# A change to a kernel

A Trainium2 kernel in raw Bass. Each change is traced through the code before it is run; then its result is given, and at the end why.

## The inputs

From the reference program:

~~~python
kernel_name = 'mk_lm_tower_d1_tok_ids4096_r4_ae824a'
~~~

The reference program's inputs, by name, type and shape:

~~~text
x: int32 [4, 1024]
mask_BS_i1_0: int32 [4, 1024]
mask_BS_i0_1: int32 [4, 1024]
L0_tok_weight: float32 [8000, 1024]
L0_tok_lora_A_cl: float32 [8000, 128]
L0_tok_lora_B_cl: float32 [128, 1024]
L0_tok_lora_A_lm: float32 [8000, 128]
L0_tok_lora_B_lm: float32 [128, 1024]
L0_tok_lora_A_cl_prime: float32 [8000, 128]
L0_tok_lora_B_cl_prime: float32 [128, 1024]
L0_attn_Wq: float32 [1024, 1024]
L0_attn_Wk: float32 [256, 1024]
L0_attn_Wv: float32 [256, 1024]
L0_attn_Wo: float32 [1024, 1024]
L0_ffn_up: float32 [16, 64, 256]
L0_ffn_down: float32 [16, 256, 64]
L0_ffn_perm: int32 [1024]
~~~

## The kernel

This version passes the check below. Parts that the changes do not touch are left out, as marked.

~~~python
import concourse.bass as bass
from concourse import mybir
from contextlib import ExitStack
F32 = mybir.dt.float32
F32R = mybir.dt.float32r
I32 = mybir.dt.int32
ALU = mybir.AluOpType
ACT = mybir.ActivationFunctionType
AX_X = mybir.AxisListType.X
P = 128
B, S, D = 4, 1024, 1024
V, R = 8000, 128
NH, NKV = 32, 8
HD = D // NH
GQ = NH // NKV
T = S // P
KT = D // P
H = S // 2
FH, FD, FM = 16, 64, 256
MT = 2 + NKV
SCALE = float(HD) ** -0.5
EPS = 1e-5
NEG = -3.0e38
C_B, C_V, C_M, C_O, C_U, NCHUNK = 0, 4, 6, 16, 24, 28
# ... lines 25 to 27 left out
PIECES = [(qt, kh, j) for qt in range(T) for kh in range(qt // 4 + 1) for j in range(GQ)]
NPIECE = len(PIECES)
FIRST = 4 * GQ
USES = [("P", k) for k in range(FIRST + 2)] + [("T", 0)] + [("P", k) for k in range(FIRST + 2, NPIECE)] + [("T", 1)]
# ... lines 32 to 37 stand in the diff
    q0 = max(H * qh, P * kt)
    return q0, H * (qh + 1) - q0
def uses_of(n):
    first = sum(SPREAD[:n])
    return list(range(first, first + SPREAD[n]))
def piece_width(k):
    qt, kh, _ = PIECES[k]
# ... lines 45 to 47 left out
def program(nc, ids, mask1, mask0, table_w, table_a1, table_a23, chunks, down, cos, sin, perm_up, perm_down, out):
    with ExitStack() as ctx:
        def sb(name, shape, dt=F32):
            return ctx.enter_context(nc.sbuf_tensor(name, shape, dt))
        def sem(name):
            return ctx.enter_context(nc.semaphore(name))
        qk_dram = nc.dram_tensor("qk_dram", (2, MT * P, S), F32, kind="Internal").ap()
        y_dram = nc.dram_tensor("y_dram", (2 * D, S), F32, kind="Internal").ap()
        z_dram = nc.dram_tensor("z_dram", (D, S), F32, kind="Internal").ap()
        m_dram = nc.dram_tensor("m_dram", (2, 2, 2, FIRST, P), F32, kind="Internal").ap()
        h = sb("h", [P, T, D])
        x_hi = sb("x_hi", [P, KT, S], F32R)
        x_lo = sb("x_lo", [P, KT, S], F32R)
        ring = sb("ring", [P, 8, 1024], F32R)
        kst = sb("kst", [P, 2, S], F32R)
        work = sb("work", [P, 3, GQ, H])
        v_all = sb("v_all", [P, T, NKV * HD])
        vg = sb("vg", [P, 2, T, HD])
# ... lines 66 to 76 stand in the diff
        stats = sb("stats", [P, T, 2, 6])
        mv = sb("mv", [P, T, 2])
        ve = sb("ve", [P, T])
        sd = sb("sd", [P, T])
        rstd = sb("rstd", [P, T])
        nwt = sb("nwt", [P, T])
        mx = sb("mx", [P, 2, GQ, T, 3])
        negm = sb("negm", [P, 2, 2, FIRST])
        m_hi = sb("m_hi", [FIRST, 2, P], F32R)
# ... lines 86 to 118 stand in the diff
        raw_in = [sem(f"raw_in{u}") for u in range(2)]
# ... lines 120 to 126 stand in the diff
        emb_ps = sem("emb_ps")
        h_set = sem("h_set")
        st_set = sem("st_set")
        mv_set = sem("mv_set")
        ln_ve = sem("ln_ve")
        ln_sd = sem("ln_sd")
        ln_nw = sem("ln_nw")
        y_set = sem("y_set")
        y_ps = sem("y_ps")
        y_hi = sem("y_hi")
        y_lo = sem("y_lo")
        v_ps = sem("v_ps")
        v_set = sem("v_set")
# ... lines 140 to 163 left out
        o_hi = sem("o_hi")
        o_lo = sem("o_lo")
        op_ps = sem("op_ps")
# ... lines 167 to 179 stand in the diff
        f_set = sem("f_set")
        stored = sem("stored")
        gate_pool = sem("gate_pool")
# ... lines 183 to 186 left out
        block = ctx.enter_context(nc.Block())
        @block.sync
        def _(sp):
# ... lines 190 to 197 stand in the diff
                sp.dma_start(raw[:, u, :], chunks[bass.ds(c, 1), :, :].rearrange("o p n -> (o p) n")).then_inc(raw_in[u], 16)
            def load_group(b, g, u, x):
                cols = slice(H * x, H * x + H)
                for row, half in ((0, 0), (1, 1), (2, 0)):
                    sp.dma_start(f32(ring[HD * row:HD * row + HD, 4 * u:4 * u + GQ, cols]),
                                 qk_dram[half, bass.ds((2 + g) * P, P), cols].rearrange("(j d) n -> d j n", d=HD)).then_inc(qk_in[u][x], 16)
# ... lines 204 to 206 left out
            def max_rows(gi, u, x):
                gate(mx_rd, gi * NUSE + USES.index(("T", x)) + 3)
                sp.dma_start(m_dram[0, u, x, :, :], f32(m_hi[:, x, :])).then_inc(m_st, 16)
                sp.dma_start(m_dram[1, u, x, :, :], f32(m_lo[:, x, :])).then_inc(m_st, 16)
                gate(m_st, (gi * 2 + x + 1) * 32)
# ... lines 212 to 221 stand in the diff
                        gate(p_lo, (b * MT + m) * 2 + hf + 3)
                        for x, src in ((0, r_hi), (1, r_lo)):
                            sp.dma_start(qk_dram[x, bass.ds(m * P, P), H * hf:H * hf + H], f32(src[:, hf, :])).then_inc(p_out[hf], 16)
                with sp.Fori(0, 3) as mm:
# ... lines 226 to 243 left out
                def group(g, u, ahead=True):
                    gi = b * NKV + g
                    max_rows(gi + 1, 1 - u, 0)
                    if ahead:
                        gate(st_ps, gi * NSTEP + 8)
                        load_group(b, g + 2, u, 0)
                        gate(st_ps, gi * NSTEP + NSTEP)
                        load_group(b, g + 2, u, 1)
                    max_rows(gi + 1, 1 - u, 1)
                with sp.Fori(0, 3) as gg:
# ... lines 254 to 263 stand in the diff
                with sp.Fori(0, T) as t:
                    gate(y_lo, (b * 2 + 1) * T + t + 3)
# ... lines 266 to 271 stand in the diff
                for x in range(4):
                    cols = slice(2 * P * x, 2 * P * x + 2 * P)
                    sp.dma_start(z_sb[:, :, cols], z_dram[:, cols].rearrange("(k p) n -> p k n", p=P)).then_inc(z_in[x], 16)
                with sp.Fori(0, T) as t:
# ... lines 276 to 282 stand in the diff
            pool.sem_inc(p_lo, 2)
            pool.sem_inc(o_lo, 2)
            pool.memset(ident[:], 0.0).then_inc(consts, 1)
# ... lines 286 to 292 left out
            pool.wait_ge(idx_ok, 1)
            def gate(s, value):
                pool.wait_ge(s, value)
                pool.sem_inc(gate_pool, 1)
# ... lines 297 to 317 stand in the diff
                def rotated_lo(m, hf):
                    gate(p_hi, (b * MT + m) * 2 + hf + 1)
                    pool.tensor_tensor(r_lo[:, hf, :], r_cos[:, hf, :], f32(r_hi[:, hf, :]), ALU.subtract).then_inc(p_lo, 1)
# ... lines 321 to 330 left out
                def group(g, u, first=False, last=False):
                    gi = b * NKV + g
                    for n in range(NSTEP):
                        if n in DIAG:
                            gate(e_set, gi * NSTEP + n + 2)
                            pool.affine_select(out=work[:, n % 3, :, 0:P], in_=work[:, n % 3, :, 0:P], compare_op=ALU.is_ge,
                                               fill=0.0, base=0, pattern=[[0, GQ], [1, P]], channel_multiplier=-1).then_inc(e_mask, 1)
                        if n == 2 and not first:
                            split_attn(g - 1, 1)
                        if n == 3 and not last:
                            if not first:
                                gate(o_ps, gi * 2)
# ... lines 343 to 348 stand in the diff
                    col = x_lo[:, bass.ds(g, 1), H * qh:H * qh + H].rearrange("p o n -> p (o n)")
                    src = x_hi[:, bass.ds(g, 1), H * qh:H * qh + H].rearrange("p o n -> p (o n)")
                    pool.tensor_tensor(col, attn[:, qh, :], f32(src), ALU.subtract).then_inc(o_lo, 1)
                gate(v_set, (b + 1) * T + 4)
                values(0, 0)
                group(0, 0, first=True)
                with pool.Fori(0, 3) as gg:
                    group(gg * 2 + 1, 1)
# ... lines 357 to 384 stand in the diff
            act.sem_inc(e_set, 1)
            act.sem_inc(gel_set, 2)
            def gate(s, value):
                act.wait_ge(s, value)
                act.sem_inc(gate_act, 1)
# ... lines 390 to 418 stand in the diff
                    act.activation(r_hi[:, hf, :], r_cos[:, hf, :], ACT.Copy).then_inc(p_hi, 1)
                with act.Fori(0, MT // 2 - 1) as mm:
                    for u in range(2):
                        rotated_hi(mm * 2 + u, 0)
                        gate(p_ps, (b * MT + mm * 2 + u + 1) * 2)
                        split_hi(b, mm + 4, 2 + u, u)
                        rotated_hi(mm * 2 + u, 1)
# ... lines 426 to 432 stand in the diff
                        act.wait_ge(st_ps, gi * NSTEP + n + 1)
                        act.activation(work[:, n % 3, :, 0:w], ps[:, 0:GQ, 0:w], ACT.Exp, scale=SCALE).then_inc(e_set, 1)
                        if n == 1 and not first:
# ... lines 436 to 441 stand in the diff
                                   attn[:, qh, :], ACT.Copy).then_inc(o_hi, 1)
                group(0, first=True)
# ... lines 444 to 465 stand in the diff
            dve.sem_inc(h_set, 2)
            dve.sem_inc(y_lo, 2)
            dve.sem_inc(p_out[0], 32)
            dve.sem_inc(p_out[1], 32)
            dve.sem_inc(mx_rd, 2)
# ... lines 471 to 474 left out
            def gate(s, value):
                dve.wait_ge(s, value)
                dve.sem_inc(gate_dve, 1)
            chain = [0]
            def link(ins):
# ... lines 480 to 548 stand in the diff
                    gate(p_ps, r + 1)
                    bank = ps[:, 2 * u + hf, :]
                    v.tensor_tensor(r_sin[:, hf, :], bank, sin_sb[:, H * hf:H * hf + H], ALU.mult).then_inc(p_sin, 1)
                    v.tensor_tensor(r_cos[:, hf, :], bank, cos_sb[:, H * hf:H * hf + H], ALU.mult).then_inc(p_cos, 1)
# ... lines 553 to 602 left out
                def group(g, u, first=False, last=False):
                    for n in range(NSTEP):
                        todo = [] if last else uses_of(n)
                        for k in todo[:2]:
                            maximum(g + 1, 1 - u, k)
                        if n == 1 and not first:
                            normalise_attn(g - 1, 1)
                        if n == 3 + LAG:
                            normalise_attn(g, 0)
                        for k in todo[2:]:
                            maximum(g + 1, 1 - u, k)
                group(0, 0, first=True)
                with dve.Fori(0, 3) as gg:
                    group(gg * 2 + 1, 1)
# ... lines 617 to 634 stand in the diff
                        gate(z_out[u], (b * (FH // 4) + pp // 2) * 16)
                    gate(dn_ps, b * (FH // 2) + pp + 1)
                    v.tensor_copy(d_out[:, u, :], ps[:, 4 + 2 * u:6 + 2 * u, :].rearrange("p a n -> p (a n)")).then_inc(dn_set, 1)
                with dve.Fori(0, T // 2) as tt:
                    for u in range(2):
# ... lines 640 to 646 stand in the diff
            def gate(s, value):
                pe.wait_ge(s, value)
                pe.sem_inc(gate_pe, 1)
# ... lines 650 to 704 stand in the diff
                    terms = [(l, rr) for k in range(KT) for l, rr in halves(
                        hi(2 + u)[:, P * k:P * k + P], lo(2 + u)[:, P * k:P * k + P],
                        x_hi[:, k, H * hf:H * hf + H], x_lo[:, k, H * hf:H * hf + H])]
                    for k, (l, rr) in enumerate(terms):
                        last = mm_(ps[:, 2 * u + hf, :], l, rr, start=k == 0, stop=k == len(terms) - 1)
# ... lines 710 to 775 left out
                def group(g, u, own, half, first=False, last=False):
                    for n in range(NSTEP):
                        todo = shares([] if last else uses_of(n), 4)
                        def maxima(k):
                            for x in todo[k]:
                                maximum(g + 1, 1 - u, x, half)
                        maxima(0)
                        scores(g, u, n, own)
                        before = (g, u, n - LAG) if n >= LAG else (g - 1, 1 - u, NSTEP + n - LAG)
                        maxima(1)
                        if n >= LAG or not first:
                            weighted(*before, False)
                            maxima(2)
                            weighted(*before, True)
                        else:
                            maxima(2)
                        maxima(3)
                group(0, 0, 0, 0, first=True)
                with pe.Fori(0, 3) as gg:
                    group(gg * 2 + 1, 1, gg, gg + 1)
                    group(gg * 2 + 2, 0, gg + 1, gg + 1)
                group(7, 1, 3, 4, last=True)
                for n in range(NSTEP - LAG, NSTEP):
# ... lines 799 to 832 stand in the diff
                    for hf in range(2):
                        for m in range(2):
                            for e in range(2):
                                w0 = ((2 * pp + e) * 2 + m) * FD
                                last = mm_(ps[FD * e:FD * e + FD, 4 + 2 * (pp % 2) + hf, :], down_sb[:, w0:w0 + FD],
# ... lines 838 to 862 left out
    wv = a["L0_attn_Wv"].T.reshape(2, 4, P, 256).transpose(0, 2, 1, 3).reshape(2, P, 1024)
# ... lines 864 to 870 left out
    inv = (np.float32(1.0) / np.float32(10000.0) ** (np.arange(0, HD, 2, dtype=np.float32) / np.float32(HD))).astype(np.float32)
    ang = np.outer(np.arange(S, dtype=np.float32), inv).astype(np.float32)
    cos = np.tile(np.repeat(np.cos(ang).T, 2, 0), (4, 1)).astype(np.float32)
    sin = (np.tile(np.repeat(np.sin(ang).T, 2, 0), (4, 1)) * np.tile(np.array([[1.0], [-1.0]]), (64, 1))).astype(np.float32)
    perm = a["L0_ffn_perm"].astype(np.int32) if a["L0_ffn_perm"].dtype != np.int32 else a["L0_ffn_perm"]
    perm_up = np.tile(perm.reshape(FH, FD), (1, 2)).T
    perm_down = perm.reshape(FH // 2, P).T
# ... lines 878 to 893 left out
~~~

## The check

Each version is built for the chip and then run in the instruction-level simulator with its race detector on. The run must end, and the outputs must be finite and agree with the reference within bounds. A version can fail by a data race, a semaphore race, a deadlock, NaN or inf, wrong values, a read of memory that it has not written, or a refusal by the build. The simulator fills memory that was never written with NaN and refuses most reads of bytes that still belong to an earlier tile. The race detector takes semaphore waits and drains, with what follows from them, as order. Queue order serves between TensorE's matmuls and transposes, except in the row-tile case below; on another engine it does not order a compute instruction's write after an earlier compute instruction's read, whatever the distance. It also counts as data races, when nothing orders them, two engines on one PSUM bank and 32-partition quadrant, reads included; two matmuls from different row tiles of one tiling mode into one bank and quadrant; and two Pool instructions in which different Q7 cores both read or both write the same 16 partitions, the cores being counted from each operand's start partition. A wait on an engine's compute instruction covers its earlier compute instructions. Most reads of SBUF or PSUM bytes last written under another tensor's name are refused, padding included.

## Change 1, to the kernel above

~~~diff
--- before.py
+++ after.py
@@ -32,6 +32,8 @@
 NUSE = len(USES)
 SPREAD = [6, 4, 3, 2, 5, 5, 5, 5, 5, 4, 3, 3]
 START = [[], []] + [list(range(NUSE * n // 6, NUSE * (n + 1) // 6)) for n in range(6)]
+V_BANKS = [0, 1, 4, 5]
+V_TURNS = {0: T - 2, 3: T - 1}
 LAG = 2
 def step_range(n):
     qh, kt = STEPS[n]
@@ -66,11 +68,11 @@
         raw = sb("raw", [P, 2, 1024])
         cos_sb = sb("cos_sb", [P, S])
         sin_sb = sb("sin_sb", [P, S])
-        a_rows = sb("a_rows", [P, 2, 3 * R])
         attn = sb("attn", [P, 2, H])
+        r_hi = sb("r_hi", [P, 2, H], F32R)
         rden = sb("rden", [P, H // HD, HD])
+        a_own = sb("a_own", [P, 2, 3 * R], F32R)
         rcol = sb("rcol", [P, H // HD, 1])
-        r_hi = sb("r_hi", [P, 2, H], F32R)
         ident = sb("ident", [P, P])
         causal = sb("causal", [P, P])
         ones = sb("ones", [P, HD])
@@ -86,33 +88,43 @@
         m_lo = sb("m_lo", [FIRST, 2, P], F32R)
         idx_raw = sb("idx_raw", [P, 3, B * T], I32)
         idx_neg = sb("idx_neg", [P, 3, B * T], I32)
-        idx_all = sb("idx_all", [P, B * T, 3], I32)
-        idx_now = sb("idx_now", [P, 2, 3], I32)
+        idx_all = sb("idx_all", [P, 3, B * T + T // 2], I32)
+        w_now = sb("w_now", [P, T], I32)
+        a_now = sb("a_now", [P, 2, 2, T // 2], I32)
         pu = sb("pu", [P, FH], I32)
-        pu_now = sb("pu_now", [P, 2, 1], I32)
         pd = sb("pd", [P, FH // 2], I32)
-        pd_now = sb("pd_now", [P, 2, 1], I32)
         ps = ctx.enter_context(nc.psum_tensor("ps", [P, 8, 512], F32))
         r_lo = attn[:].bitcast(F32R)
+        attn_flat = attn[:].rearrange("p u n -> p (u n)")
+        a_rows = [attn_flat[:, 0:3 * R], attn_flat[:, 3 * R:6 * R], rden[:].rearrange("p c i -> p (c i)")[:, 0:3 * R],
+                  vg[:].rearrange("p u t n -> p (u t n)")[:, 0:3 * R]]
+        a_t = [a_own[:], r_hi[:].rearrange("p u n -> p (u n)")[:, 0:6 * R].rearrange("p (x n) -> p x n", x=2)]
         flat = work[:].rearrange("p a j n -> p (a j n)")
-        w_rows = flat[:, 0:2048].rearrange("p (u n) -> p u n", u=2)
         y = flat[:, 2048:4096].rearrange("p (u n) -> p u n", u=2)
         r_cos = flat[:, 0:1024].rearrange("p (u n) -> p u n", u=2)
         r_sin = flat[:, 1024:2048].rearrange("p (u n) -> p u n", u=2)
         r_swap = flat[:, 2048:3072].rearrange("p (u n) -> p u n", u=2)
         gel = flat[:, 0:4096].rearrange("p (a m n) -> p a m n", a=4, m=2)
         d_out = flat[:, 4096:6144].rearrange("p (u n) -> p u n", u=2)
-        kflat = kst[:].rearrange("p u n -> p (u n)")
-        a_t = kflat[:, 0:1536].rearrange("p (u x n) -> p u x n", u=2, x=2)
+        b_w = ring[:, 0:6, :].rearrange("p a n -> p (a n)").rearrange("p (c x n) -> p c x n", c=4, x=2)
         down_sb = v_all[:].rearrange("p t n -> p (t n)")
         z_sb = x_hi[:].bitcast(F32)
         def hi(s):
             return ring[:, 2 * s, :]
         def lo(s):
             return ring[:, 2 * s + 1, :]
+        def slot(c):
+            if c < C_V:
+                return b_w[:, c, 0, :], b_w[:, c, 1, :], 768
+            if c == C_V + 1:
+                return kst[:, 0, :], kst[:, 1, :], 1024
+            s = {C_V: 3, C_M: 2, C_M + 1: 3}[c]
+            return hi(s), lo(s), 1024
         def f32(ap):
             return ap.bitcast(F32)
         loaded = sem("loaded")
+        tables_in = sem("tables_in")
+        pu_set = sem("pu_set")
         consts = sem("consts")
         idx_ok = sem("idx_ok")
         prep = sem("prep")
@@ -120,7 +132,8 @@
         w_hi = sem("w_hi")
         w_lo = sem("w_lo")
         idx_cp = sem("idx_cp")
-        gathered = [sem(f"gathered{u}") for u in range(2)]
+        w_in = [sem(f"w_in{u}") for u in range(4)]
+        a_in = [sem(f"a_in{u}") for u in range(4)]
         at_ps = sem("at_ps")
         at_hi = sem("at_hi")
         at_lo = sem("at_lo")
@@ -167,13 +180,11 @@
         op_set = sem("op_set")
         y_out = sem("y_out")
         down_in = sem("down_in")
-        pu_cp = sem("pu_cp")
-        t_in = [sem(f"t_in{u}") for u in range(2)]
+        t_in = [sem(f"t_in{u}") for u in range(4)]
         up_ps = sem("up_ps")
         gel_set = sem("gel_set")
         dn_ps = sem("dn_ps")
         dn_set = sem("dn_set")
-        pd_cp = sem("pd_cp")
         z_out = [sem(f"z_out{u}") for u in range(2)]
         z_in = [sem(f"z_in{x}") for x in range(4)]
         f_ps = sem("f_ps")
@@ -190,8 +201,8 @@
             def gate(s, value):
                 sp.wait_ge(s, value)
                 sp.sem_inc(gate_sp, 1)
-            for dst, src in ((idx_raw[:, 0, :], ids), (idx_raw[:, 1, :], mask1), (idx_raw[:, 2, :], mask0),
-                             (cos_sb[:], cos), (sin_sb[:], sin), (pu[:], perm_up), (pd[:], perm_down)):
+            sp.sem_inc(stored, 16 * T)
+            for dst, src in ((idx_raw[:, 0, :], ids), (idx_raw[:, 1, :], mask1), (idx_raw[:, 2, :], mask0)):
                 sp.dma_start(dst, src).then_inc(loaded, 16)
             def load_chunk(b, c, u):
                 gate(w_lo, b * NCHUNK + c + 1)
@@ -212,10 +223,13 @@
                 for half in range(2):
                     sp.dma_start(f32(ring[96 + half:97 + half, 4 * u:4 * u + GQ, H * x:H * x + H]),
                                  m_dram[half, u, x, :, :].rearrange("(o j t) n -> o j (t n)", o=1, j=GQ)).then_inc(m_in[x], 16)
+            for c in range(C_M):
+                load_chunk(0, c, c % 2)
+                if c == 1:
+                    for dst, src in ((cos_sb[:], cos), (sin_sb[:], sin), (pu[:], perm_up), (pd[:], perm_down)):
+                        sp.dma_start(dst, src).then_inc(tables_in, 16)
             with sp.Fori(0, B) as b:
-                for c in range(6):
-                    load_chunk(b, c, c % 2)
-                for c in range(6, 10):
+                for c in range(C_M, 10):
                     load_chunk(b, c, c % 2)
                 def store(m):
                     for hf in range(2):
@@ -254,10 +268,10 @@
                     for u in range(2):
                         group(gg * 2 + u, u)
                 group(6, 0, ahead=False)
+                for c in range(18, 20):
+                    load_chunk(b, c, c % 2)
                 gate(o_ps, (b + 1) * (2 * NKV))
                 sp.dma_start(down_sb, down).then_inc(down_in, 16)
-                for c in range(18, 20):
-                    load_chunk(b, c, c % 2)
                 with sp.Fori(0, 4) as n:
                     for u in range(2):
                         load_chunk(b, n * 2 + u + 20, u)
@@ -266,6 +280,8 @@
                     for x, src in enumerate((x_hi, x_lo)):
                         sp.dma_start(y_dram[D * x:D * x + D, bass.ds(t * P, P)].rearrange("(k p) n -> p k n", p=P),
                                      f32(src[:, :, bass.ds(t * P, P)])).then_inc(y_out, 16)
+                for c in range(C_M):
+                    load_chunk(b + 1, c, c % 2)
                 gate(y_out, (b + 1) * (32 * T))
                 for u in range(2):
                     gate(z_out[u], (b + 1) * (16 * FH // 4))
@@ -276,7 +292,7 @@
                     gate(f_set, b * T + t + 3)
                     sp.dma_start(out[bass.ds((b * T + t) * P, P), :],
                                  h[:, bass.ds(t, 1), :].rearrange("p o n -> p (o n)")).then_inc(stored, 16)
-            sp.wait_ge(stored, 16 * B * T)
+            sp.wait_ge(stored, 16 * (B + 1) * T)
         @block.gpsimd
         def _(pool):
             pool.sem_inc(w_lo, 2)
@@ -297,21 +313,35 @@
             def split_lo(b, c, s, u):
                 gate(w_hi, b * NCHUNK + c + 1)
                 pool.tensor_tensor(lo(s), raw[:, u, :], f32(hi(s)), ALU.subtract).then_inc(w_lo, 1)
+            def first_lo(b, c):
+                dst_hi, dst_lo, n = slot(c)
+                gate(w_hi, b * NCHUNK + c + 1)
+                pool.tensor_tensor(dst_lo, raw[:, c % 2, 0:n], f32(dst_hi), ALU.subtract).then_inc(w_lo, 1)
+            def lora_rows(t):
+                u = t % 4
+                for dst, table, k in ((a_rows[u][:, 0:R], table_a1, 0), (a_rows[u][:, R:3 * R], table_a23, 1)):
+                    pool.indirect_dma_start(dst, None, table, bass.IndirectOffsetOnAxis(ap=a_now[:, t // 4, k, u:u + 1], axis=0)).then_inc(a_in[u], 16)
+            pool.tensor_copy(a_now[:, 0, :, :], idx_all[:, 1:3, 0:T // 2]).then_inc(idx_cp, 1)
+            pool.wait_ge(idx_cp, 1)
+            for t in range(4):
+                lora_rows(t)
+            for c in range(C_M):
+                first_lo(0, c)
             with pool.Fori(0, B) as b:
-                for c in range(4):
-                    split_lo(b, C_B + c, c, c % 2)
-                with pool.Fori(0, T // 2) as tt:
-                    for u in range(2):
-                        n = b * T + tt * 2 + u
-                        gate(h_set, n + 1)
-                        pool.tensor_copy(idx_now[:, u, :], idx_all[:, bass.ds(n, 1), :].rearrange("p o i -> p (o i)")).then_inc(idx_cp, 1)
-                        gate(idx_cp, n + 1)
-                        for k, (dst, table, rows) in enumerate(((w_rows[:, u, :], table_w, V), (a_rows[:, u, 0:R], table_a1, V),
-                                                               (a_rows[:, u, R:3 * R], table_a23, V))):
-                            pool.indirect_dma_start(dst, None, table, bass.IndirectOffsetOnAxis(ap=idx_now[:, u, k:k + 1], axis=0)).then_inc(gathered[u], 16)
-                for c, s in ((4, 0), (5, 1), (6, 2), (7, 3)):
-                    split_lo(b, c, s, c % 2)
-                gate(emb_ps, (b + 1) * T)
+                pool.tensor_copy(w_now[:], idx_all[:, 0, bass.ds(b * T, T)]).then_inc(idx_cp, 1)
+                pool.tensor_copy(a_now[:, 1, :, :], idx_all[:, 1:3, bass.ds(b * T + T // 2, T // 2)]).then_inc(idx_cp, 1)
+                gate(idx_cp, b * 3 + 3)
+                gate(stored, (b + 1) * (16 * T))
+                for t in range(T):
+                    if t >= 4:
+                        gate(h_set, b * T + t - 4 + 3)
+                    pool.indirect_dma_start(h[:, t, :], None, table_w, bass.IndirectOffsetOnAxis(ap=w_now[:, t:t + 1], axis=0)).then_inc(w_in[t % 4], 16)
+                    if t < 4:
+                        gate(at_ps, b * T + t + 1)
+                        lora_rows(t + 4)
+                for c in (C_M, C_M + 1):
+                    first_lo(b, c)
+                gate(v_ps, (b + 1) * T)
                 gate(w_lo, b * NCHUNK + 8 + 2)
                 pool.memset(f32(kst[96:98, :, :]), 1.0).then_inc(k_ones, 1)
                 gate(k_ones, b + 1)
@@ -343,6 +373,9 @@
                             values(g + 1, 1 - u)
                         if n == 8:
                             split_attn(g, 0)
+                        if last and n in (5, 6):
+                            c = C_O + n - 5
+                            split_lo(b, c, n - 5, c % 2)
                 def split_attn(g, qh):
                     k = (b * NKV + g) * 2 + qh
                     gate(o_hi, k + 1)
@@ -357,28 +390,35 @@
                     group(gg * 2 + 2, 0)
                 group(7, 1, last=True)
                 split_attn(7, 1)
-                for c in range(16, 20):
+                for c in range(18, 20):
                     split_lo(b, c, c - 16, c % 2)
                 with pool.Fori(0, 2) as nn:
                     for k in range(4):
                         split_lo(b, nn * 4 + 20 + k, k, k % 2)
                 gate(y_out, (b + 1) * (32 * T))
-                def gather(hh, u):
-                    pool.tensor_copy(pu_now[:, u, :], pu[:, bass.ds(hh, 1)]).then_inc(pu_cp, 1)
-                    gate(pu_cp, b * FH + hh + 1)
-                    pool.indirect_dma_start(f32(kst[:, u, :]), None, y_dram, bass.IndirectOffsetOnAxis(ap=pu_now[:, u, :], axis=0)).then_inc(t_in[u], 16)
-                for u in range(2):
-                    gather(u, u)
+                pool.wait_ge(pu_set, 1)
+                pool.tensor_copy(a_now[:, 0, :, :], idx_all[:, 1:3, bass.ds((b + 1) * T, T // 2)]).then_inc(idx_cp, 1)
+                gate(idx_cp, b * 3 + 4)
+                def gather(hh):
+                    pool.indirect_dma_start(f32(x_lo[:, hh % 4, :]), None, y_dram, bass.IndirectOffsetOnAxis(ap=pu[:, hh:hh + 1], axis=0)).then_inc(t_in[hh % 4], 16)
+                for hh in range(4):
+                    gather(hh)
                 for pp in range(FH // 2):
-                    for u in range(2):
-                        if pp < FH // 2 - 1:
-                            gate(up_ps, b * (2 * FH) + (2 * pp + u) * 2 + 2)
-                            gather(2 * pp + 2 + u, u)
+                    for hh in (2 * pp, 2 * pp + 1):
+                        if hh + 4 < FH:
+                            gate(up_ps, b * (2 * FH) + hh * 2 + 2)
+                            gather(hh + 4)
+                    if 2 <= pp < 6:
+                        lora_rows(pp - 2)
+                    for c in {3: (0,), 5: (1,), 6: (2,), 7: (3,)}.get(pp, ()):
+                        first_lo(b + 1, c)
                     gate(dn_set, b * (FH // 2) + pp + 3)
-                    pool.tensor_copy(pd_now[:, pp % 2, :], pd[:, pp:pp + 1]).then_inc(pd_cp, 1)
-                    gate(pd_cp, b * (FH // 2) + pp + 1)
-                    pool.indirect_dma_start(z_dram, bass.IndirectOffsetOnAxis(ap=pd_now[:, pp % 2, :], axis=0),
+                    pool.indirect_dma_start(z_dram, bass.IndirectOffsetOnAxis(ap=pd[:, pp:pp + 1], axis=0),
                                             d_out[:, pp % 2, :], None).then_inc(z_out[pp % 2], 16)
+                for c in range(C_V, C_M):
+                    first_lo(b + 1, c)
+            for u in range(4):
+                pool.wait_ge(a_in[u], (2 * B + 1) * 32)
         @block.scalar
         def _(act):
             act.sem_inc(v_set, 4)
@@ -390,29 +430,40 @@
             def split_hi(b, pair, s, u):
                 gate(raw_in[u], (b * (NCHUNK // 2) + pair + 1) * 16)
                 act.activation(hi(s), raw[:, u, :], ACT.Copy).then_inc(w_hi, 1)
-            def layernorm(b, which):
-                act.wait_ge(ln_ve, b * 2 + which + 1)
-                act.activation(sd[:], ve[:], ACT.Sqrt).then_inc(ln_sd, 1)
-                with act.Fori(0, T // 2) as tt:
-                    for u in range(2):
-                        t = tt * 2 + u
-                        gate(y_ps, (b * 2 + which) * T + t + 1)
-                        act.activation(x_hi[:, :, bass.ds(t * P, P)],
-                                       ps[:, 4 + 2 * u:6 + 2 * u, :].rearrange("p a (k n) -> p (a k) n", n=P), ACT.Copy).then_inc(y_hi, 1)
+            def first_hi(b, c):
+                dst_hi, _, n = slot(c)
+                gate(raw_in[c % 2], (b * (NCHUNK // 2) + c // 2 + 1) * 16)
+                act.activation(dst_hi, raw[:, c % 2, 0:n], ACT.Copy).then_inc(w_hi, 1)
+            def root(ln, t):
+                gate(ln_ve, ln * T + t + 1)
+                act.activation(sd[:, t:t + 1], ve[:, t:t + 1], ACT.Sqrt).then_inc(ln_sd, 1)
+            def stream_hi(ln, t, pair):
+                gate(y_ps, ln * T + t + 1)
+                act.activation(x_hi[:, :, P * t:P * t + P], ps[:, pair:pair + 2, :].rearrange("p a (k n) -> p (a k) n", n=P), ACT.Copy).then_inc(y_hi, 1)
+            for c in range(C_M):
+                first_hi(0, c)
             with act.Fori(0, B) as b:
-                for c in range(4):
-                    split_hi(b, c // 2, c, c % 2)
-                with act.Fori(0, T // 2) as tt:
-                    for u in range(2):
-                        act.wait_ge(at_ps, b * T + tt * 2 + u + 1)
-                        act.activation(a_t[:, u, 0, :], ps[:, u, 0:3 * R], ACT.Copy).then_inc(at_hi, 1)
+                def lora_hi(t):
+                    act.wait_ge(at_ps, b * T + t + 1)
+                    act.activation(a_t[t % 2][:, 0, :], ps[:, t % 2, 0:3 * R], ACT.Copy).then_inc(at_hi, 1)
+                ln = b * 2
+                lora_hi(0)
+                for t in range(T):
+                    if t < T - 1:
+                        lora_hi(t + 1)
+                    if t >= 1:
+                        root(ln, t - 1)
+                    if t >= 2:
+                        stream_hi(ln, t - 2, 6)
+                root(ln, T - 1)
                 act.wait_ge(emb_ps, (b + 1) * T)
-                for c in range(4, 8):
-                    split_hi(b, c // 2, c - 4, c % 2)
-                layernorm(b, 0)
+                first_hi(b, C_M)
                 for t in range(T):
                     act.wait_ge(v_ps, b * T + t + 1)
-                    act.activation(v_all[:, t, :], ps[:, 4 + t % 4, 0:NKV * HD], ACT.Copy).then_inc(v_set, 1)
+                    act.activation(v_all[:, t, :], ps[:, V_BANKS[t % 4], 0:NKV * HD], ACT.Copy).then_inc(v_set, 1)
+                    if t in V_TURNS:
+                        stream_hi(ln, V_TURNS[t], 6)
+                first_hi(b, C_M + 1)
                 def rotated_hi(m, hf):
                     gate(p_add, (b * MT + m) * 2 + hf + 1)
                     act.wait_ge(p_out[hf], (b * MT + m + 1) * 32)
@@ -426,7 +477,7 @@
                 for u in range(2):
                     rotated_hi(MT - 2 + u, 0)
                     rotated_hi(MT - 2 + u, 1)
-                def group(g, first=False):
+                def group(g, first=False, last=False):
                     gi = b * NKV + g
                     for n in range(NSTEP):
                         w = step_range(n)[1]
@@ -436,6 +487,8 @@
                             attn_hi(g - 1, 1)
                         if n == 7:
                             attn_hi(g, 0)
+                        if last and n in (4, 5):
+                            split_hi(b, C_O // 2, n - 4, n - 4)
                 def attn_hi(g, qh):
                     gate(o_nm, (b * NKV + g) * 2 + qh + 2)
                     act.activation(x_hi[:, bass.ds(g, 1), H * qh:H * qh + H].rearrange("p o n -> p (o n)"),
@@ -444,22 +497,33 @@
                 with act.Fori(0, 3) as gg:
                     group(gg * 2 + 1)
                     group(gg * 2 + 2)
-                group(7)
+                group(7, last=True)
                 attn_hi(7, 1)
                 gate(st_ps, (b + 1) * (NKV * NSTEP))
-                for c in range(16, 20):
+                for c in range(18, 20):
                     split_hi(b, c // 2, c - 16, c % 2)
                 with act.Fori(0, 2) as nn:
                     for k in range(4):
                         gate(op_ps, (b * 4 + nn * 2 + k // 2 + 1) * T)
                         split_hi(b, nn * 2 + 10 + k // 2, k, k % 2)
-                layernorm(b, 1)
+                ln = b * 2 + 1
+                for t in range(T + 2):
+                    if t < T:
+                        root(ln, t)
+                    if t >= 2:
+                        stream_hi(ln, t - 2, 4 + 2 * (t % 2))
                 for hh in range(FH):
+                    for c, done in {5: ((0, 3),), 9: ((1, 7),), 12: ((2, 11),), 13: ((3, 11),)}.get(hh, ()):
+                        gate(up_ps, b * (2 * FH) + 2 * done + 2)
+                        first_hi(b + 1, c)
                     for hf in range(2):
                         act.wait_ge(up_ps, b * (2 * FH) + 2 * hh + hf + 1)
                         if hh >= 2 and hf == 0:
                             act.wait_ge(dn_ps, b * (FH // 2) + hh // 2)
                         act.activation(gel[:, 2 * (hh % 2) + hf, :, :], ps[:, 2 * hf:2 * hf + 2, :], ACT.Gelu).then_inc(gel_set, 1)
+                gate(up_ps, (b + 1) * (2 * FH))
+                first_hi(b + 1, C_V)
+                first_hi(b + 1, C_V + 1)
         @block.vector
         def _(dve):
             v = nc.vector
@@ -480,69 +544,66 @@
                 chain[0] += 1
                 ins.then_inc(prep, 1)
                 dve.wait_ge(prep, chain[0])
-            dve.wait_ge(loaded, 7 * 16)
+            dve.wait_ge(loaded, 3 * 16)
             link(v.memset(mx[:], NEG))
             link(v.tensor_tensor(idx_raw[:, 1, :], idx_raw[:, 1, :], idx_raw[:, 0, :], ALU.mult))
             link(v.tensor_tensor(idx_raw[:, 2, :], idx_raw[:, 2, :], idx_raw[:, 0, :], ALU.mult))
             link(v.tensor_scalar(idx_neg[:], idx_raw[:], 0, V, ALU.is_lt, ALU.mult))
             link(v.tensor_tensor(idx_raw[:], idx_raw[:], idx_neg[:], ALU.add))
-            link(v.tensor_scalar(idx_all[:].rearrange("p n i -> p i n"), idx_raw[:], 0, V - 1, ALU.max, ALU.min))
-            link(v.tensor_scalar(pu[FD:P, :], pu[FD:P, :], D, None, ALU.add))
+            link(v.memset(idx_all[:, :, B * T:B * T + T // 2], 0))
+            v.tensor_scalar(idx_all[:, :, 0:B * T], idx_raw[:], 0, V - 1, ALU.max, ALU.min).then_inc(idx_ok, 1)
+            dve.wait_ge(tables_in, 4 * 16)
+            v.tensor_scalar(pu[FD:P, :], pu[FD:P, :], D, None, ALU.add).then_inc(pu_set, 1)
             dve.wait_ge(consts, 5)
-            dve.sem_inc(idx_ok, 1)
-            def tile_stats(t):
+            def tile_stats(ln, t):
+                n = ln * T + t
                 for k in range(2):
-                    v.bn_stats(out=stats[:, bass.ds(t, 1), k, :].rearrange("p o n -> p (o n)"),
-                               in_=h[:, bass.ds(t, 1), H * k:H * k + H].rearrange("p o n -> p (o n)")).then_inc(st_set, 1)
-            def layernorm(b, which):
-                ln = b * 2 + which
-                gate(st_set, (ln + 1) * (2 * T))
+                    v.bn_stats(out=stats[:, t, k, :], in_=h[:, t, H * k:H * k + H]).then_inc(st_set, 1)
+                gate(st_set, n * 2 + 2)
+                v.bn_aggr(out=mv[:, t, :], in_=stats[:, t, :, :].rearrange("p k s -> p (k s)")).then_inc(mv_set, 1)
+                gate(mv_set, n + 1)
+                v.tensor_scalar(ve[:, t:t + 1], mv[:, t, 1:2], EPS, None, ALU.add).then_inc(ln_ve, 1)
+            def normalise(ln, t):
+                n = ln * T + t
+                one, inv, nw = ve[:, t:t + 1], rstd[:, t:t + 1], nwt[:, t:t + 1]
+                gate(ln_sd, n + 1)
+                v.reciprocal(inv, sd[:, t:t + 1]).then_inc(ln_nw, 1)
+                gate(ln_nw, n * 4 + 1)
+                v.scalar_tensor_tensor(nw, inv, inv, one, ALU.mult, ALU.mult).then_inc(ln_nw, 1)
+                gate(ln_nw, n * 4 + 2)
+                v.tensor_scalar(nw, nw, -0.5, 1.5, ALU.mult, ALU.add).then_inc(ln_nw, 1)
+                gate(ln_nw, n * 4 + 3)
+                v.tensor_tensor(inv, inv, nw, ALU.mult).then_inc(ln_nw, 1)
+                gate(ln_nw, n * 4 + 4)
+                v.tensor_scalar(y[:, t % 2, :], h[:, t, :], mv[:, t, 0:1], inv, ALU.subtract, ALU.mult).then_inc(y_set, 1)
+            def stream_lo(ln, t, pair):
+                gate(y_hi, ln * T + t + 1)
+                cols = slice(P * t, P * t + P)
+                v.tensor_tensor(x_lo[:, :, cols], ps[:, pair:pair + 2, :].rearrange("p a (k n) -> p (a k) n", n=P),
+                                f32(x_hi[:, :, cols]), ALU.subtract).then_inc(y_lo, 1)
+            with dve.Fori(0, B) as b:
+                def lora_lo(t):
+                    u = t % 2
+                    gate(at_hi, b * T + t + 1)
+                    v.tensor_tensor(a_t[u][:, 1, :], ps[:, u, 0:3 * R], f32(a_t[u][:, 0, :]), ALU.subtract).then_inc(at_lo, 1)
+                lora_lo(0)
+                lora_lo(1)
                 for t in range(T):
-                    v.bn_aggr(out=mv[:, t, :], in_=stats[:, t, :, :].rearrange("p k s -> p (k s)")).then_inc(mv_set, 1)
-                gate(mv_set, (ln + 1) * T)
-                v.tensor_scalar(ve[:], mv[:, :, 1], EPS, None, ALU.add).then_inc(ln_ve, 1)
-                gate(ln_sd, ln + 1)
-                v.reciprocal(rstd[:], sd[:]).then_inc(ln_nw, 1)
-                gate(ln_nw, ln * 5 + 1)
-                v.tensor_tensor(nwt[:], rstd[:], rstd[:], ALU.mult).then_inc(ln_nw, 1)
-                gate(ln_nw, ln * 5 + 2)
-                v.tensor_tensor(nwt[:], nwt[:], ve[:], ALU.mult).then_inc(ln_nw, 1)
-                gate(ln_nw, ln * 5 + 3)
-                v.tensor_scalar(nwt[:], nwt[:], -0.5, 1.5, ALU.mult, ALU.add).then_inc(ln_nw, 1)
-                gate(ln_nw, ln * 5 + 4)
-                v.tensor_tensor(rstd[:], rstd[:], nwt[:], ALU.mult).then_inc(ln_nw, 1)
-                gate(ln_nw, ln * 5 + 5)
-                def normalise(t, u):
-                    gate(y_lo, ln * T + t + 1)
-                    v.tensor_scalar(y[:, u, :], h[:, bass.ds(t, 1), :].rearrange("p o n -> p (o n)"),
-                                    mv[:, bass.ds(t, 1), 0:1].rearrange("p o n -> p (o n)"), rstd[:, bass.ds(t, 1)],
-                                    ALU.subtract, ALU.mult).then_inc(y_set, 1)
-                def split(t, u):
-                    gate(y_hi, ln * T + t + 1)
-                    cols = bass.ds(t * P, P)
-                    v.tensor_tensor(x_lo[:, :, cols], ps[:, 4 + 2 * u:6 + 2 * u, :].rearrange("p a (k n) -> p (a k) n", n=P),
-                                    f32(x_hi[:, :, cols]), ALU.subtract).then_inc(y_lo, 1)
-                normalise(0, 0)
-                normalise(1, 1)
-                with dve.Fori(0, T // 2 - 1) as tt:
-                    for u in range(2):
-                        split(tt * 2 + u, u)
-                        normalise(tt * 2 + u + 2, u)
-                split(T - 2, 0)
-                split(T - 1, 1)
-            with dve.Fori(0, B) as b:
-                with dve.Fori(0, T // 2) as tt:
-                    for u in range(2):
-                        n = b * T + tt * 2 + u
-                        gate(at_hi, n + 1)
-                        v.tensor_tensor(a_t[:, u, 1, :], ps[:, u, 0:3 * R], f32(a_t[:, u, 0, :]), ALU.subtract).then_inc(at_lo, 1)
-                        gate(emb_ps, n + 1)
-                        v.scalar_tensor_tensor(h[:, bass.ds(tt * 2 + u, 1), :].rearrange("p o n -> p (o n)"),
-                                               ps[:, 2 + 2 * u:4 + 2 * u, :].rearrange("p a n -> p (a n)"), 2.0, w_rows[:, u, :],
-                                               ALU.mult, ALU.add).then_inc(h_set, 1)
-                        gate(h_set, n + 3)
-                        tile_stats(tt * 2 + u)
-                layernorm(b, 0)
+                    n = b * T + t
+                    gate(w_in[t % 4], (b * 2 + t // 4 + 1) * 16)
+                    gate(emb_ps, n + 1)
+                    pair = 2 + 2 * (t % 2)
+                    v.scalar_tensor_tensor(h[:, t, :], ps[:, pair:pair + 2, :].rearrange("p a n -> p (a n)"), 2.0, h[:, t, :],
+                                           ALU.mult, ALU.add).then_inc(h_set, 1)
+                    gate(h_set, n + 3)
+                    tile_stats(b * 2, t)
+                    if t + 2 < T:
+                        lora_lo(t + 2)
+                    if t >= 2:
+                        stream_lo(b * 2, t - 2, 6)
+                    normalise(b * 2, t)
+                for t in (T - 2, T - 1):
+                    stream_lo(b * 2, t, 6)
                 def rotate(m, u, hf):
                     r = (b * MT + m) * 2 + hf
                     gate(p_lo, r + 1)
@@ -617,18 +678,22 @@
                     group(gg * 2 + 2, 0)
                 group(7, 1, last=True)
                 normalise_attn(7, 1)
-                def add_output(n, t):
+                def add_output(n, t, bank):
                     cols = h[:, t, bass.ds(n * 256, 256)]
                     gate(op_ps, (b * 4 + n) * T + t + 1)
-                    v.tensor_tensor(cols, ps[:, t, 0:256], cols, ALU.add).then_inc(op_set, 1)
+                    v.tensor_tensor(cols, ps[:, bank, 0:256], cols, ALU.add).then_inc(op_set, 1)
                 with dve.Fori(0, 3) as n:
                     for t in range(T):
-                        add_output(n, t)
+                        add_output(n, t, t)
                 for t in range(T):
-                    add_output(3, t)
+                    add_output(3, t, t % 4)
                     gate(op_set, (b * 4 + 3) * T + t + 1 + 8)
-                    tile_stats(t)
-                layernorm(b, 1)
+                    tile_stats(b * 2 + 1, t)
+                    if t >= 2:
+                        stream_lo(b * 2 + 1, t - 2, 4 + 2 * (t % 2))
+                    normalise(b * 2 + 1, t)
+                for t in (T - 2, T - 1):
+                    stream_lo(b * 2 + 1, t, 4 + 2 * (t % 2))
                 for pp in range(FH // 2):
                     u = pp % 2
                     if pp >= 2:
@@ -640,7 +705,6 @@
                         row = h[:, bass.ds(tt * 2 + u, 1), :].rearrange("p o n -> p (o n)")
                         gate(f_ps, b * T + tt * 2 + u + 1)
                         v.tensor_tensor(row, ps[:, 2 * u:2 * u + 2, :].rearrange("p a n -> p (a n)"), row, ALU.add).then_inc(f_set, 1)
-                gate(stored, (b + 1) * (16 * T))
         @block.tensor
         def _(pe):
             mm_ = nc.tensor.matmul
@@ -650,55 +714,58 @@
             pe.wait_ge(consts, 5)
             def halves(lhs_hi, lhs_lo, rhs_hi, rhs_lo):
                 return ((lhs_hi, rhs_hi), (lhs_lo, rhs_hi), (lhs_hi, rhs_lo))
-            def layernorm(ln):
-                with pe.Fori(0, T // 2) as tt:
-                    for u in range(2):
-                        n = ln * T + tt * 2 + u
-                        pe.wait_ge(y_set, n + 1)
-                        pe.wait_ge(y_lo, n + 1)
-                        for k in range(KT):
-                            last = nc.tensor.transpose(ps[:, 4 + 2 * u + k // 4, P * (k % 4):P * (k % 4) + P], y[:, u, P * k:P * k + P], ident[:])
-                        last.then_inc(y_ps, 1)
+            def turn_stream(ln, t, pair, ahead):
+                n = ln * T + t
+                pe.wait_ge(y_set, n + 1)
+                pe.wait_ge(y_lo, n + 3 - ahead)
+                for k in range(KT):
+                    last = nc.tensor.transpose(ps[:, pair + k // 4, P * (k % 4):P * (k % 4) + P], y[:, t % 2, P * k:P * k + P], ident[:])
+                last.then_inc(y_ps, 1)
             with pe.Fori(0, B) as b:
-                gate(w_lo, b * NCHUNK + 4 + 2)
-                def turn_rows(tt, u):
-                    pe.wait_ge(gathered[u], (b * (T // 2) + tt + 1) * 48)
+                def turn_rows(t):
+                    pe.wait_ge(a_in[t % 4], (b * 2 + t // 4 + 1) * 32)
                     for k in range(3):
-                        last = nc.tensor.transpose(ps[:, u, R * k:R * k + R], a_rows[:, u, R * k:R * k + R], ident[:])
+                        last = nc.tensor.transpose(ps[:, t % 2, R * k:R * k + R], a_rows[t % 4][:, R * k:R * k + R], ident[:])
                     last.then_inc(at_ps, 1)
-                def embed(tt, u):
-                    n = b * T + tt * 2 + u
+                def embed(t):
+                    u = t % 2
+                    n = b * T + t
                     pe.wait_ge(at_lo, n + 1)
                     pe.wait_ge(h_set, n + 1)
                     for c in range(4):
                         dst = ps[:, 2 + 2 * u + c // 2, 256 * (c % 2):256 * (c % 2) + 256]
                         terms = [(l, r) for k in range(3) for l, r in halves(
-                            a_t[:, u, 0, R * k:R * k + R], a_t[:, u, 1, R * k:R * k + R],
-                            hi(c)[:, 256 * k:256 * k + 256], lo(c)[:, 256 * k:256 * k + 256])]
+                            a_t[u][:, 0, R * k:R * k + R], a_t[u][:, 1, R * k:R * k + R],
+                            b_w[:, c, 0, 256 * k:256 * k + 256], b_w[:, c, 1, 256 * k:256 * k + 256])]
                         for k, (l, r) in enumerate(terms):
                             last = mm_(dst, l, r, start=k == 0, stop=k == len(terms) - 1)
                     last.then_inc(emb_ps, 1)
-                turn_rows(0, 0)
-                with pe.Fori(0, T // 2 - 1) as tt:
-                    turn_rows(tt, 1)
-                    embed(tt, 0)
-                    turn_rows(tt + 1, 0)
-                    embed(tt, 1)
-                turn_rows(T // 2 - 1, 1)
-                embed(T // 2 - 1, 0)
-                embed(T // 2 - 1, 1)
-                layernorm(b * 2)
-                pe.wait_ge(y_lo, (b * 2 + 1) * T + 2)
-                pe.wait_ge(h_set, (b + 1) * T + 2)
-                pe.wait_ge(w_lo, b * NCHUNK + 6 + 2)
+                pe.wait_ge(f_set, b * T + 1)
+                turn_rows(0)
+                pe.wait_ge(f_set, b * T + 2)
+                pe.wait_ge(w_lo, b * NCHUNK + C_V + 2)
                 for t in range(T):
+                    if t < T - 1:
+                        turn_rows(t + 1)
+                    embed(t)
+                    if t >= 2:
+                        turn_stream(b * 2, t - 2, 6, 1)
+                pe.wait_ge(w_lo, b * NCHUNK + C_M + 2)
+                for t in range(T):
+                    if t == 2:
+                        pe.wait_ge(h_set, (b + 1) * T + 2)
+                    pe.wait_ge(y_lo, b * 2 * T + t + 3)
                     pe.wait_ge(v_set, b * T + t + 1)
+                    wv = ((hi(3), lo(3)), (kst[:, 0, :], kst[:, 1, :]))
                     terms = [(l, r) for k in range(KT) for l, r in halves(
                         x_hi[:, k, P * t:P * t + P], x_lo[:, k, P * t:P * t + P],
-                        hi(k // 4)[:, 256 * (k % 4):256 * (k % 4) + 256], lo(k // 4)[:, 256 * (k % 4):256 * (k % 4) + 256])]
+                        *(w[:, 256 * (k % 4):256 * (k % 4) + 256] for w in wv[k // 4]))]
                     for k, (l, r) in enumerate(terms):
-                        last = mm_(ps[:, 4 + t % 4, 0:256], l, r, start=k == 0, stop=k == len(terms) - 1)
+                        last = mm_(ps[:, V_BANKS[t % 4], 0:256], l, r, start=k == 0, stop=k == len(terms) - 1)
                     last.then_inc(v_ps, 1)
+                    if t in V_TURNS:
+                        turn_stream(b * 2, V_TURNS[t], 6, 1)
+                gate(v_set, b * T + 6 + 4)
                 def projection(m, u, hf, uses=()):
                     r = (b * MT + m) * 2 + hf
                     pe.wait_ge(p_lo, r + 1)
@@ -799,34 +866,39 @@
                     weighted(7, 1, n, False)
                     weighted(7, 1, n, True)
                 gate(o_lo, (b + 1) * (2 * NKV) + 2)
-                with pe.Fori(0, 2) as nn:
-                    for nu in range(2):
-                        n = nn * 2 + nu
-                        pe.wait_ge(w_lo, b * NCHUNK + C_O + n * 2 + 2 + 2)
-                        for t in range(T):
-                            pe.wait_ge(op_set, (b * 4 + n) * T + t + 1)
-                            terms = [(l, r) for k in range(KT) for l, r in halves(
-                                x_hi[:, k, P * t:P * t + P], x_lo[:, k, P * t:P * t + P],
-                                hi(2 * nu + k // 4)[:, 256 * (k % 4):256 * (k % 4) + 256],
-                                lo(2 * nu + k // 4)[:, 256 * (k % 4):256 * (k % 4) + 256])]
-                            for k, (l, r) in enumerate(terms):
-                                last = mm_(ps[:, t, 0:256], l, r, start=k == 0, stop=k == len(terms) - 1)
-                            last.then_inc(op_ps, 1)
-                gate(op_set, (b + 1) * 32 + 8)
-                layernorm(b * 2 + 1)
+                def output(n, nu, t, bank, read):
+                    pe.wait_ge(op_set, (b * 4 + n) * T + read)
+                    terms = [(l, r) for k in range(KT) for l, r in halves(
+                        x_hi[:, k, P * t:P * t + P], x_lo[:, k, P * t:P * t + P],
+                        hi(2 * nu + k // 4)[:, 256 * (k % 4):256 * (k % 4) + 256],
+                        lo(2 * nu + k // 4)[:, 256 * (k % 4):256 * (k % 4) + 256])]
+                    for k, (l, r) in enumerate(terms):
+                        last = mm_(ps[:, bank, 0:256], l, r, start=k == 0, stop=k == len(terms) - 1)
+                    last.then_inc(op_ps, 1)
+                for n in range(3):
+                    pe.wait_ge(w_lo, b * NCHUNK + C_O + n * 2 + 2 + 2)
+                    for t in range(T):
+                        output(n, n % 2, t, t, t + 1)
+                pe.wait_ge(w_lo, b * NCHUNK + C_O + 6 + 2 + 2)
+                for t in range(T):
+                    output(3, 1, t, t % 4, t + 1 if t < 4 else t + 5)
+                    if t >= 2:
+                        turn_stream(b * 2 + 1, t - 2, 4 + 2 * (t % 2), 2)
+                for t in (T - 2, T - 1):
+                    turn_stream(b * 2 + 1, t, 4 + 2 * (t % 2), 2)
                 pe.wait_ge(y_lo, (b * 2 + 2) * T + 2)
                 pe.wait_ge(down_in, (b + 1) * 16)
                 pe.wait_ge(w_lo, b * NCHUNK + NCHUNK + 2)
                 for pp in range(FH // 2):
                     for e in range(2):
                         hh = 2 * pp + e
-                        pe.wait_ge(t_in[e], (b * (FH // 2) + pp + 1) * 16)
+                        pe.wait_ge(t_in[hh % 4], (b * (FH // 4) + hh // 4 + 1) * 16)
                         for hf in range(2):
                             pe.wait_ge(gel_set, b * (2 * FH) + 2 * hh + hf + 1)
                             for m in range(2):
                                 w0 = FM * (hh % 4) + P * m
                                 for k, w in enumerate((hi(hh // 4), lo(hh // 4))):
-                                    last = mm_(ps[:, 2 * hf + m, :], w[:, w0:w0 + P], kst[:, e, H * hf:H * hf + H], start=k == 0, stop=k == 1)
+                                    last = mm_(ps[:, 2 * hf + m, :], w[:, w0:w0 + P], x_lo[:, hh % 4, H * hf:H * hf + H], start=k == 0, stop=k == 1)
                             last.then_inc(up_ps, 1)
                     pe.wait_ge(dn_set, b * (FH // 2) + pp + 1)
                     pe.wait_ge(gel_set, b * (2 * FH) + 4 * pp + 4 + 2)
~~~

### Trace

1. Hunks, in order.
- Constants: `V_BANKS = [0, 1, 4, 5]`, `V_TURNS = {0: 6, 3: 7}`.
- Buffers: `a_own`; `a_rows` now views of `attn`, `rden`, `vg`; `a_t` on `a_own` and `r_hi`; `b_w` on ring rows 0-5; new `idx_all`, `w_now`, `a_now`; `slot(c)`.
- Semaphores: `tables_in`, `pu_set`, `w_in`, `a_in`, four `t_in`; `gathered`, `pu_cp`, `pd_cp` go.
- : tables after chunk 1, prefetch of chunks 0-5 of the next batch, `stored` seeded with 128, chunks 18-19 loaded sooner.
- Pool: gathers of table_w into `h`, LoRA rows prefetched, FFN gathers into `x_lo`.
- Act/DVE/PE: layernorm per tile, interleaved with embedding, V and output; banks 0-7 reassigned.

2. Shapes and space. `attn_flat` has 1024 columns, so 0:384 and 384:768 fit; `rden` has 16*32=512 and `vg` 2*8*32=512, both over 384. `r_hi` gives 768 of 1024. `b_w` is 4*2*768=6144, exactly six ring rows. `idx_all` has 36 columns; `bass.ds((b + 1) * T, T // 2)` at b=3 reads 32..35, which `memset(idx_all[:, :, B * T:B * T + T // 2], 0)` writes. Growth by `a_own` is offset by the removed `a_rows`, of the same 3072 bytes.

3. Start-up. Can anything use tables too early? DVE waits `loaded` 48, then gives `idx_ok`, then waits `tables_in` 64 before touching `pu`. Pool waits `pu_set` before the FFN, which also covers `pd`. cos/sin are read by DVE after its wait. SP issues the tables after chunk 1, whose gate is `w_lo`>=2, already seeded.

4. Chunk pipeline. `load_chunk(b,c)` needs w_lo >= 28b+c+1, so chunk c-2 is split. For b=0, Act and Pool split 0..5 before the loop, so SP advances. In the FFN SP blocks on chunk 2 until Pool's `first_lo(b + 1, 0)` at pp=3. Act does that hi at hh=5; Pool at pp=3 has gated up_ps of hh=7, which needs gel of hh=6, so Act is past it. Chunk 1: Pool pp=5 has gated hh=11, Act position hh=9. Chunk 2 at Act hh=12 needs only gel 11, hence the down matmul of pp 4. Chunk 3 at hh=13 needs the down matmul of pp 5. Pool's pp=6 and 7 stops come before their own scatters, but neither dependence reaches those scatters. No cycle.

5. Does prefetch overwrite live up weights? Chunk 0 is ring columns 0..1535, rows 0-1, used for hh 0-3; the wait is up_ps for `done`=3. Chunk 1 is 1536..3071, rows 1-2; done=7. Chunks 2 and 3 end at row 5, slot 2; done=11. Slot 3 and `kst` wait for all of up_ps. Pool's lo halves follow w_hi. Closed.

6. LoRA rows. Prefetch t=0..3 goes at pp 2..5, after `y_out`, which follows the last attention reads of `attn`, `rden`, `vg`. Rows t+4 wait at_ps >= 8b+t+1, the transposes of the same buffer. a_in[u] gets 32 per tile: PE waits 32(2b+1), then 32(2b+2); the tail is 32(2B+1), matching one prologue plus two per batch. idx_cp: 1 before the loop, 3 after two copies, 4 in the FFN: gates 3b+3 and 3b+4 agree.

7. `h` gathers. `stored` starts at 128, so the gate 128(b+1) means all earlier stores have landed; the final wait is 128*5. Tile 4 reuses w_in[0] only after h_set >= 8b+3, tile 0 done, and DVE had waited w_in first. The Trainium skill's DMA page says only the full 16 shows that data landed; every wait is for the full count.

8. Embedding ring, traced at t=2. PE: turn_rows(3) into bank 1 after embed(1) had waited at_lo; embed(2) waits h_set 8b+3, tile 0 drained from banks 2-3; turn_stream(0) into banks 6-7 waits y_set and y_lo 16b+2, all earlier lo. Act: lora_hi(3), root(1), stream_hi(0). DVE: tile 2, lora_lo(4), stream_lo(0), normalise(2). Could lora_lo(4) block? It needs Act lora_hi(4), after stream_hi(0); PE turn_rows(4) comes after turn_stream(0), whose y was set at DVE t=0. Normalise(2) needs root(2) at Act t=3, after lora_hi(4). No cycle. At t=7 root(7) follows Act's loop.

9. `a_t` reuse: lora_hi(t+2) waits for at_ps of tile t+2, a transpose after embed(t). The check counts a wait on an engine's compute instruction as covering its earlier compute instructions. embed(t) had waited for at_lo, so DVE's read is over too.

10. `y[t % 2]`: normalise(t) follows stream_lo(t-2), whose y_hi comes after the transposes. The first two tiles follow the previous layernorm's y_lo, waited by PE before later work. At the boundary the old `gel` reads precede PE's f work and then emb_ps.

11. V. Bank 0/1 writes follow at_lo of tiles 6 and 7; banks 4/5 from t=2 wait all h_set. V(0) waits y_lo for tile 0; turn_stream(6) waits tile 5's lo; Act evacuates V(0), then stream_hi(6). turn_stream(7) after V(3) needs lo(6), which DVE does. V(6), V(7) wait theirs. Projection banks 0/1 last held V tiles 4 and 5: `gate(v_set, b * T + 6 + 4)` covers six tiles past the seed 4. The ones memset in `kst` now waits v_ps for all eight tiles, so Wv's second half is consumed. Chunk 7 into slot 3 is copied after all v_ps.

12. Attention tail. Chunks 16-17 go to slots 0-1, rows 0-3, in group 7. That group has u=1, rows 4-7, and computes no further maxima (`last=True`); Act has waited st_ps of group 7, so group 6's scores are over. SP loads nothing ahead in group 6. Where 16 and 17 are loaded is in left-out lines, unchanged by the diff.

13. Output and second layernorm. Output n=3, t<4 waits 8(4b+3)+t+1: tile t of n=2 was added, with seed 8. For t>=4, +t+5 gives tile t-4 of n=3. turn_stream(0) into banks 4-5 waits y_set(0), which follows DVE's n=2 adds. y_lo n+1 drains tile n-2. The Act order root(t), stream_hi(t-2) matches DVE's stats(t), stream_lo(t-2), normalise(t). stream_hi overwrites columns of a tile whose outputs were issued before its transposes.

14. Does per-tile arithmetic on DVE rely on queue order? Each step gates st_set, mv_set, ln_sd or ln_nw at 4n+1..4. `scalar_tensor_tensor(nw, inv, inv, one, mult, mult)` is rstd²·ve, as before. WAR on `mv`, `rstd`, `sd` into the next layernorm is ordered through y_set, y_ps, y_hi.

15. FFN gathers into `x_lo` slices 0-3 wait for all y_out, so the stores have read it; refill waits up_ps of the same hh; PE waits t_in[hh%4] 16(4b+hh//4+1), four uses each. The next batch's banks: f_set 8b+1 (seed 2) frees 0-1, then 8b+2 frees 2-3; banks 4-5 were copied by DVE before those f adds.

16. Weighing: no fault is found in the printed lines. The riskiest new access is the chunk prefetch into ring rows 0-5 while up weights are live; `gate(up_ps, b * (2 * FH) + 2 * done + 2)` closes it. What remains open is in left-out lines, such as the kst loads. The forecast is a pass.

Verdict before the run: it passes the check (chance of passing: 79 in 100).

### Result

The version deadlocked.

~~~text
DeadlockException: Deadlock detected!
simulate(): machine quiescent with 5 timeline(s) still parked — deadlock:
  Core 0: DVE waits for ACT, ACT waits for PE, PE waits for DVE.
  The program has branches, so an instruction said to be still to come may never run.
  Core 0: DVE is stuck at I-4800 (EventSemaphore, just before kernel.py:570): ln_sd (Sem127) is 8 and must be >= 9. ACT I-1680 (Activation, kernel.py:439) adds 1 on each pass of its loop, and ACT is stuck in that loop at I-2269; 15 more instructions would add to it.
  Core 0: ACT is stuck at I-2269 (EventSemaphore, just before kernel.py:432): op_ps (Sem166) is 27 and must be >= 32. PE I-8246 (Matmult, kernel.py:876) adds 1 on each pass of its loop, and PE is stuck in that loop at I-8971; 31 more instructions would add to it.
  Core 0: PE is stuck at I-8971 (EventSemaphore, just before kernel.py:722): y_set (Sem129) is 8 and must be >= 9. DVE I-2649 (TensorScalarPtr, kernel.py:578) adds 1 on each pass of its loop, and DVE is stuck in that loop at I-4800; 15 more instructions would add to it.
  Core 0: SP is stuck at I-671 (EventSemaphore, just before kernel.py:281): y_lo (Sem132) is 10 and must be >= 11. DVE I-2729 (TensorTensor, kernel.py:582) adds 1 on each pass of its loop, and DVE is stuck in that loop at I-4800; 15 more instructions would add to it.
  Core 0: PL is stuck at I-1395 (EventSemaphore, just before kernel.py:315): w_hi (Sem108) is 26 and must be >= 27. ACT I-1767 (Activation, kernel.py:436) adds 1 on each pass of its loop, and ACT is stuck in that loop at I-2269; 17 more instructions would add to it.
~~~

## Trying a fix

In batch 0, ACT is stuck on op_ps: 27, needs 32. PE has finished the 24 tiles of outputs 0 to 2 and tiles 0 to 2 of output 3; the new turn_stream(0) then waits for y_set 9. DVE must normalise tile 0 for that, and waits for ln_sd 9, which root(ln, 0) gives. ACT reaches root only after its split loop, where chunk 26 (nn=1, k=2) demands all 32 outputs. Interleaving turn_stream with output 3 closed this cycle; SP at y_lo 10 and Pool at w_hi 26 are followers. Slots 2 and 3 still hold output 3's weights, so the op_ps gate must stay. Chunks 26 and 27 must instead be split after the layernorm loop. Chunks 24 and 25 need only op_ps 24 and can stay ahead of it.

~~~diff
--- before.py
+++ after.py
@@ -503,8 +503,7 @@
                 for c in range(18, 20):
                     split_hi(b, c // 2, c - 16, c % 2)
-                with act.Fori(0, 2) as nn:
-                    for k in range(4):
-                        gate(op_ps, (b * 4 + nn * 2 + k // 2 + 1) * T)
-                        split_hi(b, nn * 2 + 10 + k // 2, k, k % 2)
+                for k in range(6):
+                    gate(op_ps, (b * 4 + k // 2 + 1) * T)
+                    split_hi(b, 10 + k // 2, k % 4, k % 2)
                 ln = b * 2 + 1
                 for t in range(T + 2):
@@ -513,4 +512,7 @@
                     if t >= 2:
                         stream_hi(ln, t - 2, 4 + 2 * (t % 2))
+                for k in range(2, 4):
+                    gate(op_ps, (b + 1) * (4 * T))
+                    split_hi(b, 13, k, k % 2)
                 for hh in range(FH):
                     for c, done in {5: ((0, 3),), 9: ((1, 7),), 12: ((2, 11),), 13: ((3, 11),)}.get(hh, ()):
~~~

ACT now gives every root and stream_hi without needing output 3 complete, so PE, DVE and ACT can advance tile by tile. The eight splits keep their order, slots, raw halves and w_hi counts. PE needs w_lo for chunks 26 and 27 only after all transposes, and SP's y_dram stores need no w_lo. The main risk is a second fault in the FFN prefetch or batch boundary, which this run never reached. Chance of passing: 77 in 100.

The patched version passed the check.

The pass confirms that the cycle is gone and that nothing behind it trips the check; the patched version was not run on a chip. The patch cures the fault and leaves the change in place. It gives up an overlap: chunks 26 and 27 now follow `stream_hi` of the last tile, although their gate is already met after `stream_hi` of tile 5. So the place after the layernorm loop was not the only one possible, as "must instead" suggests. The sentence that ACT gives every root and `stream_hi` without needing output 3 complete is also too wide. `root(ln, 7)` needs the last tile of output 3, and PE issues the transposes for `stream_hi` of tiles 5 to 7 only after that tile. What the patch removes is the wait for all of output 3 ahead of `root(ln, 0)`. Neither hunk was run alone.

## Why change 1 failed

The deciding rule comes from the code: an in-order engine must not hold, behind a wait for the end of a phase, work that the phase itself now needs. Before the change PE finished all 32 output groups ahead of its second layernorm, so no output waited on a root of that layernorm, and Act's unchanged loop could safely ask for the whole phase first. A chip would hang too; the Trainium skill's page on debugging hangs names unsatisfiable semaphore waits as a cause.

The trace in hindsight. Step 13 went wrong. It says "The Act order root(t), stream_hi(t-2) matches DVE's stats(t), stream_lo(t-2), normalise(t)", which is true inside that loop, but it never asked whether Act can enter it. The context lines just above, `with act.Fori(0, 2) as nn:` and its `gate(op_ps, ...)`, should have been evaluated for their last trip and set against PE's new order. Both are printed.

Step 4 ended with "No cycle", but traced only the start-up and the FFN prefetch, not chunks 20 to 27. Step 16 then found no fault in the printed lines and put the open risk on left-out ones. The counts in steps 6 and 7 hold on a recount, and the patched version's pass gives no sign against them.

To carry over. When a change interleaves one engine's formerly finished phase with the next, evaluate the last trip of every unchanged gate on that phase's semaphore in the other engines, and check that nothing the interleaved work needs stands behind that gate.
